# A change to a kernel

A Trainium2 kernel in raw Bass. Each change is traced through the code before it is run; then its result is given, and at the end why.

## The inputs

From the reference program:

~~~python
kernel_name = 'mk_hybrid_d1_jaxref_r8_64d692'
~~~

The reference program's inputs, by name, type and shape:

~~~text
L0_attn_a_x: float32 [16, 256, 128]
L0_attn_a_wq: float32 [128, 128]
L0_attn_a_bq: float32 [128]
L0_attn_a_wk: float32 [128, 128]
L0_attn_a_bk: float32 [128]
L0_attn_a_wv: float32 [128, 128]
L0_attn_a_bv: float32 [128]
L0_attn_a_wo: float32 [128, 128]
L0_attn_a_bo: float32 [128]
L0_attn_b_W_qkv: float32 [128, 384]
L0_attn_b_b_qkv: float32 [384]
L0_attn_b_W_proj: float32 [128, 128]
L0_attn_b_b_proj: float32 [128]
L0_ffn_Wr: float32 [128, 8]
L0_ffn_Wg: float32 [8, 128, 512]
L0_ffn_Wu: float32 [8, 128, 512]
L0_ffn_Wd: float32 [8, 512, 128]
~~~

## The kernel

This version passes the check below. Parts that the changes do not touch are left out, as marked.

~~~python
import struct
from contextlib import ExitStack
import concourse.bass as bass
from concourse import mybir
F32 = mybir.dt.float32
BF16 = mybir.dt.bfloat16
I32 = mybir.dt.int32
ALU = mybir.AluOpType
ACT = mybir.ActivationFunctionType
AX_X = mybir.AxisListType.X
P = 128
B, T, D = 16, 256, 128
H, HD = 16, 8
NBLK = B * T // P
TERMS = 6
ROWS = TERMS * HD
E, HID = 8, 512
HB = HID // P
G = 2
GBLK = NBLK // G
NT = 2 * GBLK + E - 1
CST_DESC, CST_TILE, CST_HEAD, CST_TRIU = 0, E, E + NT, E + NT + P
CST_COLS = CST_TRIU + P
TILES = G * NT
EPS = 1e-5
NEG = -3.0e38
MINUS_ONES = struct.unpack("<f", bytes([0x80, 0xBF, 0x80, 0xBF]))[0]
DEPTH_SCALE = float(12.0 ** -0.5)
PCH = 23
POS = [8 * (h // 8) + 4 * (h % 2) + (h % 8) // 2 for h in range(H)]
RING = 3
RSQRT_MAGIC = float(0x5F3759DF)
def after(eng, sem, value):
    if isinstance(value, int) and value <= 0:
        return
    eng.wait_ge(sem, value)
class Layer:
    pass
def build(nc, A, out):
    with ExitStack() as ctx:
        def sb(name, shape, dt=F32):
            return ctx.enter_context(nc.sbuf_tensor(name, shape, dt))
        def psum(name):
            return ctx.enter_context(nc.psum_tensor(name, [P, 512], F32))
        def sem(name):
            return ctx.enter_context(nc.semaphore(name))
        def dram(name, shape, dt=F32):
            return nc.dram_tensor(name, shape, dt, kind="Internal").ap()
# ... lines 49 to 76 left out
        on = sb("on", [P, D])
# ... lines 78 to 87 left out
        wg = sb("wg", [P, E * HID])
# ... lines 89 to 116 left out
        wgc = [sb(f"wgc{i}", [P, HID]) for i in range(2)]
# ... lines 118 to 142 left out
        r_sem = {n: sem("R_" + n) for n in ["xn", "T_ps", "T", "lg_ps", "lg", "d12", "e12", "pickb", "cnt_ps", "cnt",
                                            "slots", "x"]}
        r_scat = [sem(f"R_scat{g}") for g in range(G)]
        r_gat = [[sem(f"R_gat{g}{q}") for q in range(4)] for g in range(G)]
        f_sem = {n: sem("F_" + n) for n in ["T_ps", "xT", "wg", "wu", "g", "u", "silu", "h", "y_ps", "y"]}
# ... lines 148 to 150 left out
        def link(ins):
            chain[0] += 1
            ins.then_inc(s_chain, 1)
            nc.vector.wait_ge(s_chain, chain[0])
        SEMS = ["w", "w_vo", "wp", "bcol_ps", "bcol", "xs", "xT_ps", "xT", "qk_ps", "qk", "split", "scr_w", "stack",
# ... lines 156 to 158 left out
        def layer(tag, causal):
            L = Layer()
            L.tag, L.causal = tag, causal
            L.s = {n: sem(f"{tag}_{n}") for n in SEMS}
            L.w_in = sb(f"w_in{tag}", [P, 4, D])
            L.w_perm = sb(f"w_perm{tag}", [P, 2, D])
            L.b_in = sb(f"b_in{tag}", [1, 2, D])
            L.b_wide = sb(f"b_wide{tag}", [P, 2, D])
            L.b_perm = sb(f"b_perm{tag}", [1, 2, D])
            L.b_col = sb(f"b_col{tag}", [P, 2])
            L.pe_hook = L.act_hook = L.dve_hook = L.pool_hook = L.sp_hook = None
            return L
        LA = layer("A", True)
        LB = layer("B", False)
        LB.s["pT"] = LB.s["exp"]
        def kcols(L):
            return 384 if L.causal else 512
        def pe_setup(pe, L):
            s = L.s
            pe.wait_ge(s["wp"], 4)
            pe.wait_ge(s_const_dve, 2)
            for o in range(2):
                last = nc.tensor.matmul(psM[:, o:o + 1], L.b_perm[0:1, o, :], ones_row[0:1, 0:1],
                                        start=(o == 0), stop=True, skip_group_check=True)
            last.then_inc(s["bcol_ps"], 1)
# ... lines 184 to 196 left out
        def pe_qk(pe, L, j):
            s = L.s
            after(pe, s["xT"], j + 1)
            for o in range(2):
                last = nc.tensor.matmul(psM[:, o * T:(o + 1) * T], L.w_perm[:, o, :], xT[j % 3][:],
                                        start=(o == 0), stop=True, skip_group_check=True)
            last.then_inc(s["qk_ps"], 1)
        def pe_qsum(pe, L, j):
            s = L.s
            after(pe, s["col"], 4 * j + 2)
            after(pe, s["v"], j - 1)
            after(pe, s["bc"], 2 * (j - 1))
            nc.tensor.matmul(psM[:, 0:T], head_ones, absq[:],
                             start=True, stop=True, skip_group_check=True).then_inc(s["qsum_ps"], 1)
        def pe_rows(pe, L, j):
            s = L.s
            after(pe, s["col"], 4 * j + 4)
            after(pe, s["qsum"], j + 1)
            for i in range(4):
                last = nc.tensor.transpose(psM[0:1, i * P:(i + 1) * P], st[:, i:i + 1], ident[:])
            last.then_inc(s["row_ps"], 1)
# ... lines 218 to 240 left out
            def out_transposes(qb):
                for q in range(4):
                    last = nc.tensor.transpose(psN[:, q * P:(q + 1) * P], oT[:, q, qb * P:(qb + 1) * P], ident[:])
                last.then_inc(s["tO_ps"], 1)
            def out_transpose_on(qb):
                after(pe, s["on"], 2 * bO + qb + 1)
                nc.tensor.transpose(psN[:, 0:P], on[:], ident[:]).then_inc(s["onT_ps"], 1)
            def out_project(qb):
                after(pe, s["onT"], 2 * bO + qb + 1)
                nc.tensor.matmul(psN[:, P:2 * P], onT[:], L.w_in[:, 3, :], start=True, stop=True).then_inc(s["y"], 1)
            def max_transposes(b, u):
                for qb in range(2):
                    src = mxu if L.causal else mx3
                    last = nc.tensor.transpose((psM, psN)[u][0:8, qb * P:(qb + 1) * P], src[:, u, qb, :], ident[:])
                last.then_inc(s["mT"], 1)
# ... lines 256 to 259 left out
                def scores(half):
                    ps, q_, k_ = psS[par], qst[rS], kst[rS]
                    q0 = slice(half * P, half * P + P)
                    n = P if L.causal and half == 0 else T
                    c0 = (P if L.causal else T) * half
                    return nc.tensor.matmul(ps[:, c0:c0 + n], q_[r64, t, q0], k_[r64, t, 0:n],
                                            start=(half == 0), stop=True, skip_group_check=True)
                def scores_t(half):
                    ps, q_, k_ = psT[1 - par], qst[rT], kst[rT]
                    q0 = P if L.causal and half == 1 else 0
                    c0 = T * half
                    return nc.tensor.matmul(ps[:, c0:c0 + T - q0], k_[m64, t, half * P:half * P + P], q_[m64, t, q0:T],
                                            start=True, stop=True, skip_group_check=True)
# ... lines 273 to 362 left out
        def act_setup(act, L):
            act.wait_ge(L.s["bcol_ps"], 1)
            nc.scalar.activation(L.b_col[:], psM[:, 0:2], ACT.Copy).then_inc(L.s["bcol"], 1)
            act.wait_ge(L.s["bcol"], 1)
        def act_xT(act, L, j):
            after(act, L.s["xT_ps"], j + 1)
            after(act, L.s["v_ps"], j - 2)
            nc.scalar.activation(xT[j % 3][:], psM[:, 0:T], ACT.Copy).then_inc(L.s["xT"], 1)
        def act_qk(act, L, j, o):
            s = L.s
            after(act, s["qk_ps"], j + 1)
            after(act, s["split"], 4 * j)
            if not L.causal:
                after(act, s["col"], 4 * j)
            nc.scalar.activation(qk[:, o, :], psM[:, o * T:(o + 1) * T], ACT.Identity,
                                 bias=L.b_col[:, o:o + 1]).then_inc(s["qk"], 1)
        def act_abs(act, L, j):
            after(act, L.s["qk"], 2 * j + 2)
            after(act, L.s["qsum_ps"], j)
            nc.scalar.activation(absq[:], qk[:, 0, :], ACT.Abs).then_inc(L.s["col"], 1)
        def act_sum(act, L, j, i):
            s = L.s
            after(act, s["row_ps"], j)
            after(act, s["col"], 4 * j)
            src = (qk[:, 0, :], qk[:, 1, :], xT[j % 3][:])[i - 1]
            if i == 3:
                after(act, s["xT"], j + 1)
            nc.scalar.activation(junk[:, i - 1, :], src, ACT.Square if i == 1 else ACT.Abs,
                                 accum_out=st[:, i:i + 1]).then_inc(s["col"], 1)
# ... lines 392 to 396 left out
            def split_copy(i):
                after(act, s["qk"], 2 * (j + 1))
                after(act, s["scr_w"], 96 * j)
                after(act, s["split"], 4 * j + 2 * i)
                src = qk if i == 0 else rest
                nc.scalar.activation(part[:, :, i, :], src[:], ACT.Copy).then_inc(s["split"], 1)
            def high_max(b, u, ring):
                after(act, s["mT"], 2 * b + u + 1)
                after(act, s["mscr"], 16 * (2 * b + u))
                if L.causal:
                    nc.scalar.activation(mrow[0:8, 0, :], (psM, psN)[u][0:8, 0:T], ACT.Copy).then_inc(s["m1"], 1)
                else:
                    after(act, s["bc"], 2 * (b + 1))
                    nc.scalar.activation(mrow[0:8, 0, :], (psM, psN)[u][0:8, 0:T], ACT.Identity,
                                         bias=neg_shift[ring][0:8, u:u + 1]).then_inc(s["m1"], 1)
            def evac_oT(b, half):
                after(act, s["PV"], 4 * b + 2 * half + 2)
                after(act, s["tO_ps"], 2 * b)
                nc.scalar.activation(oT[:, 2 * half:2 * half + 2, :], psO[half][:].rearrange("p (a t) -> p a t", a=2),
                                     ACT.Copy).then_inc(s["oT"], 1)
            def evac_onT(qb):
                after(act, s["onT_ps"], 2 * bO + qb + 1)
                after(act, s["y"], 2 * bO + qb)
                nc.scalar.activation(onT[:], psN[:, 0:P], ACT.Copy).then_inc(s["onT"], 1)
# ... lines 421 to 458 left out
        def dve_setup(dve, L):
            s = L.s
            dve.wait_ge(s["w"], 16 * 4)
            for o in range(2):
                nc.vector.tensor_copy(L.w_perm[:, o, :].rearrange("p (a t i) -> p a t i", a=2, t=8),
                                      L.w_in[:, o, :].rearrange("p (t a i) -> p a t i", a=2, t=8)).then_inc(s["wp"], 1)
                nc.vector.tensor_copy(L.b_perm[:, o, :].rearrange("p (a t i) -> p a t i", a=2, t=8),
                                      L.b_in[:, o, :].rearrange("p (t a i) -> p a t i", a=2, t=8)).then_inc(s["wp"], 1)
        def dve_xs(dve, L, j):
            after(dve, L.s["xT_ps"], j)
            for k in range(2):
                blk = 2 * j + k
                ins = nc.vector.tensor_scalar(xs[:, k, :].unsqueeze(1), x[:, bass.ds(blk, 1), :],
                                              mean_rstd[:, bass.ds(blk, 1), 0:1].rearrange("p a b -> p (a b)"),
                                              mean_rstd[:, bass.ds(blk, 1), 1:2].rearrange("p a b -> p (a b)"),
                                              ALU.subtract, ALU.mult)
            ins.then_inc(L.s["xs"], 1)
        def dve_seed(dve, L, b):
            s = L.s
            after(dve, s["pool"], PCH * b + 2)
            nc.vector.tensor_scalar(prow[0:1, 6, :].bitcast(I32), prow[0:1, 4, :].bitcast(I32), 1, None,
                                    ALU.logical_shift_right).then_inc(s["seed"], 1)
            after(dve, s["seed"], 2 * b + 1)
            nc.vector.tensor_scalar(prow[0:1, 7, :].bitcast(I32), prow[0:1, 6, :].bitcast(I32), -1.0,
                                    RSQRT_MAGIC, ALU.mult, ALU.add).then_inc(s["seed"], 1)
        def dve_qmax(dve, L, j):
            after(dve, L.s["qsum_ps"], j + 1)
            after(dve, L.s["row_ps"], j)
            nc.vector.tensor_reduce(st[:, 0:1], psM[:, 0:T], AX_X, ALU.max).then_inc(L.s["qsum"], 1)
# ... lines 488 to 500 left out
        def dve_step(dve, L, j, c, P_, V_, S_, T_, O_):
# ... lines 502 to 504 left out
            C_ = not L.causal and 0 <= j - 1 < B
            def split_rest(i):
                after(dve, s["qk"], 2 * (j + 1))
                after(dve, s["split"], 4 * j + 2 * i + 1)
                o = part[:, :, 2, :] if i else rest[:]
                nc.vector.tensor_tensor(out=o, in0=rest[:] if i else qk[:], in1=part[:, :, i, :],
                                        op=ALU.subtract).then_inc(s["split"], 1)
            def low_max(b, u, ring):
                after(dve, s["m1"], 2 * b + u + 1)
                shift = 0.0 if L.causal else neg_shift[ring][0:8, u:u + 1]
                nc.vector.scalar_tensor_tensor(out=mrow[0:8, 1, :], in0=(psM, psN)[u][0:8, 0:T], scalar=shift,
                                               in1=mrow[0:8, 0, :], op0=ALU.add,
                                               op1=ALU.subtract).then_inc(s["m2"], 1)
            def normalise(qb):
                after(dve, s["tO_ps"], 2 * bO + qb + 1)
                after(dve, s["onT_ps"], 2 * bO + qb)
                o4 = psN[:].rearrange("p (h c) -> p h c", c=32)
                nc.vector.reciprocal(rden[:], o4[:, :, HD]).then_inc(s["rden"], 1)
                after(dve, s["rden"], 2 * bO + qb + 1)
                nc.vector.tensor_tensor(out=on[:].rearrange("p (h c) -> p h c", c=HD), in0=o4[:, :, 0:HD],
                                        in1=rden[:].unsqueeze(2).to_broadcast([P, H, HD]),
                                        op=ALU.mult).then_inc(s["on"], 1)
            def residual(qb):
                after(dve, s["y"], 2 * bO + qb + 1)
                after(dve, s["xb"], bO + 1)
                blk = x[:, bass.ds(2 * bO + qb, 1), :]
                nc.vector.tensor_tensor(out=blk, in0=blk, in1=psN[:, P:2 * P].unsqueeze(1),
                                        op=ALU.add).then_inc(s["x1"], 1)
            for h in range(H):
                if L.causal and ((h == 8 and S_) or (h == 0 and T_)):
                    b, u = (bS, 0) if h == 8 else (bT, 1)
                    after(dve, s["mx"], 16 * b + 8 * u + 8)
                    after(dve, s["mT"], 2 * b + u - 1)
                    nc.vector.tensor_tensor(out=mxu[:, u], in0=mx3[:, u, 0:2, :], in1=mx3[:, u, 0:3:2, :],
                                            op=ALU.max).then_inc(s["mxu"], 1)
                if S_:
# ... lines 541 to 549 left out
                    nc.vector.tensor_reduce(mx3[:, u, 0:n, pos:pos + 1].rearrange("p a b -> p (a b)"),
                                            psS[h % 2][:, 0:kcols(L)].rearrange("p (a k) -> p a k", a=n),
                                            AX_X, ALU.max).then_inc(s["mx"], 1)
                if h == 0 and P_:
                    dve_xs(dve, L, j)
# ... lines 555 to 593 left out
        def pool_xb(pool, L, j):
            after(pool, L.s["xs"], j + 1)
            two = x[:, 2 * j:2 * j + 2, :]
            nc.gpsimd.tensor_tensor(out=two, in0=two, in1=L.b_wide[:, 1, :].unsqueeze(1).to_broadcast([P, 2, D]),
                                    op=ALU.add).then_inc(L.s["xb"], 1)
        def pool_chain(pool, L, b):
# ... lines 600 to 614 left out
            for n, (o, a, b_, op) in enumerate(ops):
                if n > 0:
                    after(pool, s["pool"], PCH * b + n)
                if n == 6:
                    after(pool, s["seed"], 2 * (b + 1))
                nc.gpsimd.tensor_tensor(out=o, in0=a, in1=b_, op=op).then_inc(s["pool"], 1)
        def pool_split(pool, L, j):
            s = L.s
            nothing = zero[:, 0:1].unsqueeze(2).to_broadcast([P, 2, T])
            after(pool, s["qk"], 2 * (j + 1))
            after(pool, s["scr_w"], 96 * j)
            for n, (o, a, b_, op) in enumerate(((part[:, :, 0, :], qk[:], nothing, ALU.add),
                                                (rest[:], qk[:], part[:, :, 0, :], ALU.subtract),
                                                (part[:, :, 1, :], rest[:], nothing, ALU.add),
                                                (part[:, :, 2, :], rest[:], part[:, :, 1, :], ALU.subtract))):
                if n > 0:
                    after(pool, s["split"], 4 * j + n)
                nc.gpsimd.tensor_tensor(out=o, in0=a, in1=b_, op=op).then_inc(s["split"], 1)
        def pool_step(pool, L, j, c, P_, V_, S_, T_, O_):
            s = L.s
# ... lines 635 to 637 left out
            if P_:
# ... lines 639 to 641 left out
                if L.causal and j == 0:
                    for r in range(RING):
                        nc.gpsimd.memset(vp[r][:], 0.0).then_inc(s_mset, 1)
                    pool.wait_ge(s_mset, RING)
                    for r in range(RING):
                        nc.gpsimd.memset(vp[r][:, :, :, HD:HD + 1], 1.0).then_inc(s_mset, 1)
            if not L.causal and 0 <= j - 1 < B:
                pool_chain(pool, L, j - 1)
# ... lines 650 to 655 left out
            if L.causal and T_:
                for h in range(H):
                    after(pool, s["exp"], 16 * bT + h + 1)
                    d = pT[:, (h ^ 1) % 8, 0:384].rearrange("p (a k) -> p a k", a=3)[:, 0:3:2, :]
                    nc.gpsimd.affine_select(out=d, in_=d, compare_op=ALU.is_ge, fill=0.0, base=0,
                                            pattern=[[0, 2], [1, P]], channel_multiplier=-1).then_inc(s["pT"], 1)
                    if L.pool_hook:
# ... lines 663 to 678 left out
        def sp_stack(sp, L, b, o):
            s, r = L.s, b % 3
            if o == 0:
                after(sp, s["scr_w"], 96 * (b + 1))
                after(sp, s["ST"], 16 * (b - 2))
                after(sp, s_mset, 2 * RING)
            st = (qst, kst)[o]
            for par in range(2):
                sp.dma_start(st[r][64 * par:64 * par + ROWS, :, :],
                             scr_part[o, 64 * par:64 * par + 64].rearrange("(t i) r q -> (i r) t q", t=8)
                             ).then_inc(s["stack"], 16)
# ... lines 690 to 692 left out
            def max_rows(b, u, r):
                after(sp, s["m2"], 2 * b + u + 1)
                after(sp, s["mrow"], 32 * (2 * b + u))
                sp.dma_start(scr_m[u], mrow[:]).then_inc(s["mscr"], 16)
                after(sp, s["mscr"], 16 * (2 * b + u + 1))
                for par in range(2):
                    sp.dma_start(qst[r][64 * par + ROWS:64 * par + ROWS + 2, 4 * u:4 * u + 4, :],
                                 scr_m[u, 4 * par:4 * par + 4].rearrange("t k q -> k t q")).then_inc(s["mrow"], 16)
            def beside(point):
                if L.sp_hook:
                    L.sp_hook(sp, j, point)
# ... lines 704 to 718 left out
        def pipeline(step, eng, L, first=0):
            def flags(j):
                return [0 <= j < B] + [0 <= j - d < B for d in (2, 2, 3, 4)]
            for j in range(first, B + 4):
                step(eng, L, j, j % 3, *flags(j))
        def dve_ln_moments(dve, lo, hi):
            for k in range(lo, hi):
                ins = nc.vector.bn_stats(bn6[:, k, :], x[:, k, :])
            link(ins)
            for k in range(lo, hi):
                ins = nc.vector.bn_aggr(mean_rstd[:, k, :], bn6[:, k, :])
            link(ins)
        def dve_ln_stats(dve, lo, hi, done):
            dve_ln_moments(dve, lo, hi)
            dve_ln_root(lo, hi, done)
        def dve_ln_root(lo, hi, done):
            ve, y, a = (nwt[:, i, lo:hi] for i in range(3))
            link(nc.vector.tensor_scalar(ve, mean_rstd[:, lo:hi, 1], EPS, None, ALU.add))
            rsqrt(ve, y, a)
            nc.vector.tensor_copy(mean_rstd[:, lo:hi, 1], y).then_inc(done, 1)
        def rsqrt(v, y, a):
            link(nc.vector.tensor_scalar(a.bitcast(I32), v.bitcast(I32), 1, None, ALU.logical_shift_right))
            link(nc.vector.tensor_scalar(y.bitcast(I32), a.bitcast(I32), -1.0, RSQRT_MAGIC, ALU.mult, ALU.add))
            for _ in range(3):
                link(nc.vector.scalar_tensor_tensor(out=a, in0=y, scalar=-0.5, in1=y, op0=ALU.mult, op1=ALU.mult))
                link(nc.vector.tensor_tensor(out=a, in0=a, in1=v, op=ALU.mult))
                link(nc.vector.scalar_tensor_tensor(out=y, in0=a, scalar=1.5, in1=y, op0=ALU.add, op1=ALU.mult))
        def tiles_done(p, count):
            return 16 * ((count + 1 - p) // 2)
        def ffn_over(eng, l):
            eng.wait_ge(f_sem["y"], TILES * (l + 1))
            for i in range(2):
                eng.wait_ge(f_st[i], tiles_done(i, TILES * (l + 1)))
        def layer_over(eng, L):
            s = L.s
            for name, count in (("x1", 2 * B), ("y", 2 * B), ("exp", 16 * B), ("PV", 4 * B), ("oT", 2 * B),
                                ("onT", 2 * B), ("stack", 64 * B), ("mrow", 64 * B), ("v", B), ("split", 4 * B),
                                ("pT", 16 * B)):
                eng.wait_ge(s[name], count)
        def logit_bank(g, i):
            return psO[0] if g == 1 and i < 3 else psM
        AHEAD = NT + 29
        AHEAD_XS = (AHEAD, AHEAD + 2)
        AHEAD_XT = (AHEAD + 1, AHEAD + 6)
        AHEAD_QK = (AHEAD + 2, AHEAD + 7)
        AHEAD_ABS = (AHEAD + 3, AHEAD + 8)
        AHEAD_QSUM = (AHEAD + 4, AHEAD + 9)
        AHEAD_ROWS = (AHEAD + 5, AHEAD + 10)
        ROUTE_LN, ROUTE_XN, ROUTE_T, ROUTE_LG, ROUTE_PICK, ROUTE_CNT, ROUTE_SLOT = 0, 2, 3, 4, 5, 7, 8
        def dve_ln_at(dve, h, lo, done, times):
            if h < 8:
                for k in (lo + 2 * h, lo + 2 * h + 1):
                    ins = nc.vector.bn_stats(bn6[:, k, :], x[:, k, :])
                if h == 7:
                    link(ins)
            elif h < 10:
                for k in range(lo + 8 * (h - 8), lo + 8 * (h - 7)):
                    ins = nc.vector.bn_aggr(mean_rstd[:, k, :], bn6[:, k, :])
                link(ins)
            elif h == 10:
                dve_ln_root(lo, lo + GBLK, done)
                dve.wait_ge(done, times)
        def dve_tokens(dve, n, lo, hi):
            for k in range(lo, hi):
                nc.vector.tensor_scalar(xn[:, k, :], x[:, k, :], mean_rstd[:, k, 0:1], mean_rstd[:, k, 1:2],
                                        ALU.subtract, ALU.mult).then_inc(r_sem["xn"], 1)
        def pe_tokens(pe, n, i):
            g, r = n % G, r_sem
            pe.wait_ge(r["xn"], GBLK * n + 4 * i + 4)
            if i > 0:
                pe.wait_ge(r["T"], 4 * n + i)
            for m in range(4):
                last = nc.tensor.transpose(psM[:, m * P:(m + 1) * P],
                                           xn[:, g * GBLK + 4 * i + m, :], ident[:])
            last.then_inc(r["T_ps"], 1)
        def pe_logits(pe, n, i):
            g, r = n % G, r_sem
            pe.wait_ge(r["T"], 4 * n + (4 if g == 0 else i + 1))
            for m in range(4):
                k = 4 * i + m
                last = nc.tensor.matmul(logit_bank(g, i)[:, E * k:E * k + E], xnT[i][:, m * P:(m + 1) * P], wr[:],
                                        start=True, stop=True, skip_group_check=True)
            last.then_inc(r["lg_ps"], 1)
        def pe_counts(pe, n):
            r = r_sem
            pe.wait_ge(r["pickb"], n + 1)
            rhs = pickb[:].rearrange("p k e -> p (k e)")
            ps = psM
            nc.tensor.matmul(ps[:, 0:P], triu[:], rhs, start=True, stop=True, skip_group_check=True)
            nc.tensor.matmul(ps[:, P:2 * P], onesb[:], rhs, start=True, stop=True,
                             skip_group_check=True).then_inc(r["cnt_ps"], 1)
        def pe_route(pe, l, k):
            n, free = 2 * l + 1, l * TILES + k + 1
            if k in (ROUTE_T, ROUTE_LG, ROUTE_CNT):
                pe.wait_ge(f_sem["xT"], free)
            if k == ROUTE_T:
                pe_tokens(pe, n, 3)
            if k == ROUTE_LG:
                pe_logits(pe, n, 3)
            if k == ROUTE_CNT:
                pe_counts(pe, n)
            for b in range(2 if l == 0 else 0):
                if k in (AHEAD_XT[b], AHEAD_QK[b], AHEAD_QSUM[b], AHEAD_ROWS[b]):
                    pe.wait_ge(f_sem["xT"], min(free, (l + 1) * TILES))
                if k == AHEAD_XT[b]:
                    pe_xT(pe, LB, b)
                if k == AHEAD_QK[b]:
                    pe_qk(pe, LB, b)
                if k == AHEAD_QSUM[b]:
                    pe_qsum(pe, LB, b)
                if k == AHEAD_ROWS[b]:
                    pe_rows(pe, LB, b)
        def act_tokens(act, n, i):
            r = r_sem
            act.wait_ge(r["T_ps"], 4 * n + i + 1)
            after(act, r["lg_ps"], 4 * (n - 1) + i + 1)
            nc.scalar.activation(xnT[i][:], psM[:], ACT.Copy).then_inc(r["T"], 1)
        def act_weights(act, n):
            r = r_sem
            act.wait_ge(r["d12"], n + 1)
            nc.scalar.activation(e1[:], v12[:, 2, :], ACT.Exp).then_inc(r["e12"], 1)
        def act_route(act, l, k):
            if k == ROUTE_T:
                act_tokens(act, 2 * l + 1, 3)
            if k == ROUTE_CNT:
                act_weights(act, 2 * l + 1)
            for b in range(2 if l == 0 else 0):
                if k == AHEAD_XT[b]:
                    act_xT(act, LB, b)
                if k == AHEAD_QK[b]:
                    act_sum(act, LB, b, 3)
                    act_qk(act, LB, b, 0)
                    act_qk(act, LB, b, 1)
                if k == AHEAD_ABS[b]:
# ... lines 853 to 856 left out
        def dve_counts(dve, n):
            r = r_sem
            dve.wait_ge(r["cnt_ps"], n + 1)
            nc.vector.tensor_copy(counts[:], psM[:, 0:2 * P]).then_inc(r["cnt"], 1)
            dve.wait_ge(r["cnt"], n + 1)
        def dve_logits(dve, n, lo, hi, count):
            r = r_sem
            dve.wait_ge(r["lg_ps"], 4 * n + hi)
            c0, c1 = 4 * E * lo, 4 * E * hi
            nc.vector.tensor_copy(lg[:].rearrange("p k e -> p (k e)")[:, c0:c1],
                                  logit_bank(n % G, hi - 1)[:, c0:c1]).then_inc(r["lg"], 1)
            dve.wait_ge(r["lg"], count)
        def dve_route(dve, l, k):
# ... lines 870 to 883 left out
            if k == ROUTE_CNT:
                dve_counts(dve, n)
            if k == ROUTE_SLOT:
                dve_route_part(dve, n, 2)
            if ROUTE_SLOT < k <= ROUTE_SLOT + 5:
                dve_route_part(dve, n, k - ROUTE_SLOT + 2)
            for b in range(2 if l == 0 else 0):
                if k == AHEAD_QSUM[b]:
# ... lines 892 to 896 left out
        def dve_route_part(dve, n, stage):
            g = n % G
            r = r_sem
            w = wgt[g]
            shape = [P, GBLK, E]
            desc = cst[:, CST_DESC:CST_DESC + E].unsqueeze(1).to_broadcast(shape)
            def wide(a):
                return a.unsqueeze(2).to_broadcast(shape)
            if stage < 2:
                i = stage
# ... lines 907 to 942 left out
                c, d = 0, 1
                for sh in (1, 2, 4):
                    nc.vector.tensor_copy(pc[:, d, 0:sh], pc[:, c, 0:sh])
                    link(nc.vector.tensor_tensor(out=pc[:, d, sh:], in0=pc[:, c, sh:], in1=pc[:, c, :E - sh], op=ALU.add))
                    c, d = d, (2 if d == 1 else 1)
                link(nc.vector.tensor_tensor(out=pc[:, 3, :], in0=end, in1=pc[:, 0, :], op=ALU.subtract))
            if stage == 6:
                link(nc.vector.tensor_tensor(out=b[:], in0=a[:], in1=cnt, op=ALU.subtract))
                link(nc.vector.tensor_tensor(out=a[:], in0=b[:], in1=pre, op=ALU.add))
                link(nc.vector.tensor_tensor(out=b[:], in0=a[:], in1=pc[:, 3, :].unsqueeze(1).to_broadcast(shape),
                                             op=ALU.add))
                for i in range(2):
                    link(nc.vector.tensor_tensor(out=a[:], in0=b[:], in1=pick[i][:], op=ALU.mult))
                    link(nc.vector.tensor_reduce(slotf[:, i, :], a[:], AX_X, ALU.add))
            if stage == 7:
                tile0 = cst[0:1, CST_TILE:CST_TILE + NT]
                link(nc.vector.tensor_tensor(out=cmpt[:], in0=end[0:1].unsqueeze(1).to_broadcast([1, NT, E]),
                                             in1=tile0.unsqueeze(2).to_broadcast([1, NT, E]), op=ALU.is_le))
                link(nc.vector.tensor_reduce(tef[:], cmpt[:], AX_X, ALU.add))
                link(nc.vector.tensor_scalar(tef[:], tef[:], float(E - 1), float(HID), ALU.min, ALU.mult))
                nc.vector.tensor_copy(te[:, g * NT:(g + 1) * NT], tef[:]).then_inc(r["slots"], 1)
                nc.vector.tensor_copy(slot[g][:], slotf[:]).then_inc(r["slots"], 1)
        def pool_scatter(pool, n, pair):
            g, k, i = n % G, pair // 2, pair % 2
            if pair == 0:
                pool.wait_ge(r_sem["slots"], 2 * (n + 1))
            nc.gpsimd.indirect_dma_start(
                xg[g], bass.IndirectOffsetOnAxis(ap=slot[g][:, i, k:k + 1], axis=0),
                xn[:, g * GBLK + k, :], None).then_inc(r_scat[g], 16)
        def pool_gather(pool, n, pair):
            g, k, i = n % G, pair // 2, pair % 2
            if pair == 0:
                for p in range(2):
                    pool.wait_ge(f_st[p], tiles_done(p, NT * (n + 1)))
                if g == 1:
                    pool.wait_ge(r_scat[0], 16 * 2 * GBLK * (n // G + 1))
                    pool.wait_ge(r_scat[1], 16 * 2 * GBLK * (n // G + 1))
            nc.gpsimd.indirect_dma_start(
                gb[g][:, pair, :], None, eo[g],
                bass.IndirectOffsetOnAxis(ap=slot[g][:, i, k:k + 1], axis=0)).then_inc(r_gat[g][k // 4], 16)
        def pool_ffn(pool, l):
            n0 = l * TILES
            for pair in range(2 * GBLK):
                pool.wait_ge(f_sem["y"], n0 + ROUTE_SLOT + 4 + 3 * pair // 4)
                pool_scatter(pool, 2 * l + 1, pair)
            for pair in range(2 * GBLK):
                pool.wait_ge(f_sem["y"], n0 + NT + 2 * pair // 3 + 1)
                pool_gather(pool, 2 * l, pair)
            if l == 0:
                pool_xb(pool, LB, 0)
                pool_split(pool, LB, 0)
                pool_xb(pool, LB, 1)
                pool_chain(pool, LB, 0)
                pool_split(pool, LB, 1)
        def dve_add_expert(n, k, i):
            blk = x[:, bass.ds(k, 1), :]
            w = wgt[0][:, i, bass.ds(k, 1)]
            nc.vector.scalar_tensor_tensor(out=blk, in0=gb[0][:, bass.ds(2 * k + i, 1), :], scalar=w,
                                           in1=blk, op0=ALU.mult, op1=ALU.add).then_inc(r_sem["x"], 1)
        def dve_combine_0(dve, l, k):
            n = 2 * l + 1
            dve_add_expert(n, k, 0)
            dve.wait_ge(r_sem["x"], 2 * GBLK * (n - 1) + 2 * k + 1)
            dve_add_expert(n, k, 1)
        def dve_combine_1(dve, n, q):
            dve.wait_ge(r_gat[1][q], 16 * 8 * (n // G + 1))
            for i in range(2):
                for k in range(4 * q, 4 * q + 4):
                    blk = x[:, GBLK + k, :]
                    nc.vector.scalar_tensor_tensor(out=blk, in0=gb[1][:, 2 * k + i, :], scalar=wgt[1][:, i, k:k + 1],
                                                   in1=blk, op0=ALU.mult, op1=ALU.add).then_inc(r_sem["x"], 1)
                dve.wait_ge(r_sem["x"], 2 * GBLK * n + 8 * q + 4 * (i + 1))
        def tile_loop(step, eng, l, before=None, behind=None):
            for k in range(TILES + 2):
                if before is not None:
                    before(eng, l, k)
                step(eng, l, k, k % 2)
                if behind is not None:
                    behind(eng, l, k)
        def live(k, d):
            return 0 <= k + d < TILES
        def expert(eng, l, t):
            if t == NT:
                eng.wait_ge(r_sem["slots"], 4 * l + 4)
            return eng.value_load(te[0:1, t:t + 1], min_val=0, max_val=(E - 1) * HID)
        def pe_tile(pe, l, k, p):
            f, n0 = f_sem, l * TILES
            def tokens(t, p):
                after(pe, f_ld[p], 8 * (n0 + t - p) + 16)
                after(pe, f["xT"], n0 + t)
                if t == ROUTE_T + 1:
                    after(pe, r_sem["T"], 4 * (2 * l + 2))
                if t == ROUTE_LG + 1:
                    after(pe, r_sem["lg"], 3 * l + 3)
                if t == ROUTE_CNT + 1:
                    after(pe, r_sem["cnt"], 2 * l + 2)
                for b in range(2 if l == 0 else 0):
                    if t == AHEAD_XT[b] + 1:
# ... lines 1041 to 1050 left out
            if live(k, 0):
                after(pe, f["xT"], n0 + k + 1)
                after(pe, f["wg"], n0 + k + 1)
                after(pe, f["silu"], n0 + k - 1)
                for hb in range(HB):
                    cols = slice(hb * P, (hb + 1) * P)
                    last = nc.tensor.matmul(psS[p][:, cols], wgc[p][:, cols], xTt[p][:],
                                            start=True, stop=True, skip_group_check=True)
                last.then_inc(f["g"], 1)
                after(pe, f["wu"], n0 + k + 1)
                after(pe, f["h"], n0 + k - 1)
                for hb in range(HB):
                    cols = slice(hb * P, (hb + 1) * P)
                    last = nc.tensor.matmul(psT[p][:, cols], wuc[p][:, cols], xTt[p][:],
                                            start=True, stop=True, skip_group_check=True)
                last.then_inc(f["u"], 1)
            if live(k, 1):
                tokens(k + 1, 1 - p)
            if live(k, -1):
                e = expert(pe, l, k - 1)
                after(pe, f["h"], n0 + k)
                after(pe, f["y"], n0 + k - 1)
                for hb in range(HB):
                    last = nc.tensor.matmul(psN[:, 0:P], hT[1 - p][:, hb, :], wd[:, bass.ds(e + hb * P, P)],
                                            start=(hb == 0), stop=(hb == HB - 1))
                last.then_inc(f["y_ps"], 1)
        def act_tile(act, l, k, p):
            f, n0 = f_sem, l * TILES
            def tokens(t, p):
                after(act, f["T_ps"], n0 + t + 1)
                after(act, f["u"], n0 + t - 1)
                nc.scalar.activation(xTt[p][:], psM[:, 0:P], ACT.Copy).then_inc(f["xT"], 1)
            def weights(t, p):
                e = expert(act, l, t)
                after(act, f["u"], n0 + t - 1)
                nc.scalar.activation(wuc[p][:], wu[:, bass.ds(e, HID)], ACT.Copy).then_inc(f["wu"], 1)
            if k == 0:
                weights(0, 0)
                tokens(0, 0)
            if live(k, 1):
                weights(k + 1, 1 - p)
            if live(k, 0):
                after(act, f["g"], n0 + k + 1)
                after(act, f["h"], n0 + k - 1)
                nc.scalar.activation(sg[p][:], psS[p][:], ACT.Silu).then_inc(f["silu"], 1)
            if live(k, 1):
                tokens(k + 1, 1 - p)
        def dve_tile(dve, l, k, p):
            f, n0 = f_sem, l * TILES
            def weights(t, p):
                e = expert(dve, l, t)
                after(dve, f["g"], n0 + t - 1)
                nc.vector.tensor_copy(wgc[p][:], wg[:, bass.ds(e, HID)]).then_inc(f["wg"], 1)
            if k == 0:
                weights(0, 0)
            if live(k, -2):
                after(dve, f["y_ps"], n0 + k - 1)
                after(dve, f_st[p], 8 * (n0 + k - 2 - p))
                nc.vector.tensor_copy(ysb[p][:], psN[:, 0:P]).then_inc(f["y"], 1)
            if live(k, 1):
                weights(k + 1, 1 - p)
            if live(k, 0):
                after(dve, f["silu"], n0 + k + 1)
                after(dve, f["u"], n0 + k + 1)
                after(dve, f["y_ps"], n0 + k - 1)
                nc.vector.tensor_tensor(out=hT[p][:].rearrange("p a c -> p (a c)"), in0=sg[p][:], in1=psT[p][:],
                                        op=ALU.mult).then_inc(f["h"], 1)
        def sp_tile(sp, l, k, p, g_load, g_store):
            f, n0 = f_sem, l * TILES
            if k == 0:
                for t in range(2):
                    after(sp, f["T_ps"], n0)
                    sp.dma_start(xin[t][:], xg[0][t * P:(t + 1) * P, :]).then_inc(f_ld[t], 16)
            if live(k, 2):
                row0 = (k + 2 - g_load * NT) * P
                after(sp, f["T_ps"], n0 + k + 1)
                sp.dma_start(xin[p][:], xg[g_load][row0:row0 + P, :]).then_inc(f_ld[p], 16)
            if live(k, -2):
                row0 = (k - 2 - g_store * NT) * P
                after(sp, f["y"], n0 + k - 1)
                sp.dma_start(eo[g_store][row0:row0 + P, :], ysb[p][:]).then_inc(f_st[p], 16)
        block = ctx.enter_context(nc.Block())
        def load_layer(sp, L, weights, biases):
            for i, (w, b) in enumerate(zip(weights, biases)):
                done = L.s["w"] if i < 2 else L.s["w_vo"]
                sp.dma_start(L.w_in[:, i, :], w).then_inc(done, 16)
                row_ = b.rearrange("(a n) -> a n", a=1)
                sp.dma_start(L.b_in[0:1, i, :] if i < 2 else L.b_wide[:, i - 2, :],
                             row_ if i < 2 else row_.to_broadcast([P, D])).then_inc(done, 16)
        def sp_ffn(sp, l):
            def dispatched(g):
                sp.wait_ge(r_scat[g], 16 * 2 * GBLK * (l + 1))
            dispatched(0)
            if l > 0:
# ... lines 1145 to 1155 left out
        def pool_beside(l):
            s = (LA, LB)[l].s
            def hook(pool, j, h):
                if l == 1 and j < 7:
# ... lines 1160 to 1170 left out
                if l == 1 and j == 15 and h == 1:
                    pool.wait_ge(s_ln[2], 1)
                    for k in range(GBLK):
                        nc.gpsimd.tensor_scalar(xn[:, k, :], x[:, k, :], mean_rstd[:, k, 0:1], mean_rstd[:, k, 1:2],
                                                ALU.subtract, ALU.mult).then_inc(r_sem["xn"], 1)
                if l == 1 and j in (17, 18) and h == 0:
                    for i in range(H):
                        pool.wait_ge(s["exp"], 16 * (j - 3) + i + 1)
                        pool_scatter(pool, 2, 16 * (j - 17) + i)
            return hook
        def sp_beside(sp, j, point):
            experts = slice(2 * point, 2 * point + 2)
            if j in (3, 4):
                w, name = ((wg, "L0_ffn_Wg"), (wu, "L0_ffn_Wu"))[j - 3]
                sp.dma_start(w[:].rearrange("p (e h) -> p e h", e=E)[:, experts, :],
                             A[name].rearrange("e c h -> c e h")[:, experts, :]).then_inc(s_wffn, 16)
            if j == 5:
                for e in (2 * point, 2 * point + 1):
                    sp.dma_start(wd[:, e * HID:(e + 1) * HID].rearrange("p (k d) -> p k d", k=HB),
                                 A["L0_ffn_Wd"][e].rearrange("(k p) d -> p k d", p=P)).then_inc(s_wffn, 16)
            if j == 6:
# ... lines 1192 to 1206 left out
        def pe_beside(l):
            L, n = (LA, LB)[l], 2 * l
            def hook(pe, j, h):
                if (j, h) == ((1, 15), (2, 0))[l]:
# ... lines 1211 to 1222 left out
                if j == 16 and h == 8:
                    pe.wait_ge(r_sem["lg"], 3 * l + 1)
                if j == 16 and h == 11:
                    pe.wait_ge(L.s["m2"], 2 * (B - 1) - 1)
                    pe_counts(pe, n)
                    pe.wait_ge(r_sem["cnt"], n + 1)
                if j == 19 and h in (0, 2, 4):
                    if h == 0:
# ... lines 1231 to 1236 left out
                if l == 0 and j == 19 and h == 10:
                    pe.wait_ge(r_sem["slots"], 2)
                    pe_setup(pe, LB)
            return hook
        def act_beside(l):
            def hook(act, j, h):
                if j == 16 and 3 <= h < 7:
                    act_tokens(act, 2 * l, h - 3)
                if j == 16 and h == 11:
                    act_weights(act, 2 * l)
                if j == 19 and h in (1, 3, 5):
                    act_tokens(act, 2 * l + 1, h // 2)
                if l == 0 and j == 19 and h == 14:
                    act_setup(act, LB)
            return hook
        def dve_beside(l):
            n = 2 * l
            def hook(dve, j, h):
# ... lines 1255 to 1273 left out
                if j == 14:
                    if h == 0:
                        dve.wait_ge((LA, LB)[l].s["x1"], GBLK)
                    dve_ln_at(dve, h, 0, s_ln[n], 1)
                if l == 0 and j == 15 and h % 4 == 1:
# ... lines 1279 to 1291 left out
                if j == 18 and h in (6, 8):
                    if h == 6:
                        dve.wait_ge((LA, LB)[l].s["x1"], NBLK - 4)
                        dve_ln_stats(dve, GBLK, NBLK - 4, s_ln[n + 1])
                        dve.wait_ge(s_ln[n + 1], 1)
                    else:
                        dve_tokens(dve, n + 1, GBLK, NBLK - 4)
                if l == 0 and j == 18 and h == 15:
                    dve_setup(dve, LB)
            return hook
        LA.sp_hook = sp_beside
        for l, L in enumerate((LA, LB)):
            L.pe_hook, L.act_hook, L.dve_hook, L.pool_hook = pe_beside(l), act_beside(l), dve_beside(l), pool_beside(l)
        def dve_behind(dve, l, k):
# ... lines 1306 to 1317 left out
        def dve_ln_tail(dve, l, i):
            if i == 0:
                dve.wait_ge(r_sem["x"], 2 * GBLK * (2 * l + 1))
            for h in ((0, 1, 2, 3, 4), (5, 6, 7, 8), (9, 10))[i]:
                dve_ln_at(dve, h, 0, s_lnB, 1)
        @block.sync
        def _(sp):
            sp.dma_start(x[:, 0:4, :], x_dram[:, 0:4, :]).then_inc(s_xin, 16)
            load_layer(sp, LA, [A["L0_attn_a_w" + c] for c in "qkvo"], [A["L0_attn_a_b" + c] for c in "qkvo"])
            sp.dma_start(x[:, 4:GBLK, :], x_dram[:, 4:GBLK, :]).then_inc(s_xrest, 16)
            sp.dma_start(x[:, GBLK:, :], x_dram[:, GBLK:, :]).then_inc(s_xlast, 16)
            sp.dma_start(cst[:], A["const"]).then_inc(s_cst, 16)
            pipeline(sp_step, sp, LA)
            sp_ffn(sp, 0)
            pipeline(sp_step, sp, LB, 2)
            sp_ffn(sp, 1)
            sp.wait_ge(r_sem["x"], 2 * GBLK * 3)
            sp.dma_start(out_dram[:, 0:GBLK, :], x[:, 0:GBLK, :]).then_inc(s_out, 16)
            for q in range(4):
                lo = GBLK + 4 * q
                sp.wait_ge(r_sem["x"], 2 * GBLK * 3 + 8 * (q + 1))
                sp.dma_start(out_dram[:, lo:lo + 4, :], x[:, lo:lo + 4, :]).then_inc(s_out, 16)
            sp.wait_ge(s_out, 16 * 5)
        @block.gpsimd
        def _(pool):
            nc.gpsimd.memset(ident[:], 0.0).then_inc(s_const, 1)
            nc.gpsimd.memset(trib[:], 0.0).then_inc(s_const, 1)
            pool.wait_ge(s_const, 2)
            nc.gpsimd.affine_select(out=ident[:], in_=ident[:], compare_op=ALU.not_equal, fill=1.0, base=0,
                                    pattern=[[-1, P]], channel_multiplier=1).then_inc(s_const, 1)
            nc.gpsimd.affine_select(out=trib[:], in_=trib[:], compare_op=ALU.is_ge, fill=NEG, base=0,
                                    pattern=[[-1, P]], channel_multiplier=1).then_inc(s_const, 1)
            for r in range(RING):
                if r == 0:
                    nc.gpsimd.memset(zero[:], 0.0).then_inc(s_zero, 1)
                ins = nc.gpsimd.memset(kst[r][:].rearrange("p t q -> p (t q)").bitcast(F32), MINUS_ONES)
            pipeline(pool_step, pool, LA)
            pool_ffn(pool, 0)
            pool.wait_ge(s_half, 2)
# ... lines 1357 to 1361 left out
        def _(act):
            act_setup(act, LA)
            pipeline(act_step, act, LA)
            for l in range(2):
                layer_over(act, (LA, LB)[l])
                act.wait_ge(r_sem["slots"], 4 * l + 2)
                tile_loop(act_tile, act, l, before=act_route)
                if l == 0:
                    ffn_over(act, 0)
                    act.wait_ge(r_sem["x"], 2 * GBLK)
                    pipeline(act_step, act, LB, 2)
        @block.vector
        def _(dve):
# ... lines 1375 to 1379 left out
            nc.vector.tensor_copy(identb[:], ident[:]).then_inc(s_const_dve, 1)
            dve_setup(dve, LA)
            pipeline(dve_step, dve, LA)
            for l in range(2):
                layer_over(dve, (LA, LB)[l])
                dve_logits(dve, 2 * l + 1, 0, 3, 3 * l + 2)
                dve.wait_ge(r_sem["slots"], 4 * l + 2)
                tile_loop(dve_tile, dve, l, before=dve_route, behind=dve_behind)
                if l == 0:
# ... lines 1389 to 1392 left out
        def _(pe):
            pe.wait_ge(s_const, 4)
            pe_setup(pe, LA)
            pipeline(pe_step, pe, LA)
            for l in range(2):
                layer_over(pe, (LA, LB)[l])
                pe.wait_ge(r_sem["slots"], 4 * l + 2)
                pe.wait_ge(LB.s["bcol"], 1)
                tile_loop(pe_tile, pe, l, before=pe_route)
                if l == 0:
                    ffn_over(pe, 0)
                    pipeline(pe_step, pe, LB, 2)
def constants():
    import numpy as np
    c = np.zeros((P, CST_COLS), np.float32)
    c[:, CST_DESC:CST_DESC + E] = E - np.arange(E)
    c[:, CST_TILE:CST_TILE + NT] = P * np.arange(NT)
    p = np.arange(P)
    c[:, CST_HEAD:CST_HEAD + P] = p[:, None] // HD == p[None, :] // HD
    c[:, CST_TRIU:CST_TRIU + P] = p[:, None] < p[None, :]
    return c
_INS = ['L0_attn_a_x', 'L0_attn_a_wq', 'L0_attn_a_bq', 'L0_attn_a_wk', 'L0_attn_a_bk', 'L0_attn_a_wv',
        'L0_attn_a_bv', 'L0_attn_a_wo', 'L0_attn_a_bo', 'L0_attn_b_W_qkv', 'L0_attn_b_b_qkv',
        'L0_attn_b_W_proj', 'L0_attn_b_b_proj', 'L0_ffn_Wr', 'L0_ffn_Wg', 'L0_ffn_Wu', 'L0_ffn_Wd']
_OUTS = [((16, 256, 128), 'float32')]
def kernel(**inputs):
# ... lines 1419 to 1424 left out
    for name in _INS:
        a = _np.ascontiguousarray(inputs[name])
        arrays[f"in_{name}"] = a
        args[name] = nc.dram_tensor(f"in_{name}", a.shape, _mybir.dt.from_np(a.dtype), kind="ExternalInput").ap()
    arrays["in_const"] = constants()
    args["const"] = nc.dram_tensor("in_const", (P, CST_COLS), F32, kind="ExternalInput").ap()
    shape, dtype = _OUTS[0]
    out = nc.dram_tensor("out_0", shape, _mybir.dt.from_np(_np.dtype(dtype)), kind="ExternalOutput").ap()
# ... lines 1433 to 1436 left out
~~~

## The check

Each version is built for the chip and then run in the instruction-level simulator with its race detector on. The run must end, and the outputs must be finite and agree with the reference within bounds. A version can fail by a data race, a semaphore race, a deadlock, NaN or inf, wrong values, a read of memory that it has not written, or a refusal by the build. The simulator fills memory that was never written with NaN and refuses most reads of bytes that still belong to an earlier tile. The race detector takes semaphore waits and drains, with what follows from them, as order. Queue order serves between TensorE's matmuls and transposes, except in the row-tile case below; on another engine it does not order a compute instruction's write after an earlier compute instruction's read, whatever the distance. It also counts as data races, when nothing orders them, two engines on one PSUM bank and 32-partition quadrant, reads included; two matmuls from different row tiles of one tiling mode into one bank and quadrant; and two Pool instructions in which different Q7 cores both read or both write the same 16 partitions, the cores being counted from each operand's start partition. A wait on an engine's compute instruction covers its earlier compute instructions. Most reads of SBUF or PSUM bytes last written under another tensor's name are refused, padding included.

## Change 1, to the kernel above

~~~diff
--- before.py
+++ after.py
@@ -807,6 +807,7 @@
             nc.tensor.matmul(ps[:, 0:P], triu[:], rhs, start=True, stop=True, skip_group_check=True)
             nc.tensor.matmul(ps[:, P:2 * P], onesb[:], rhs, start=True, stop=True,
                              skip_group_check=True).then_inc(r["cnt_ps"], 1)
+        POOL_COPIES = ROUTE_SLOT + 5
         def pe_route(pe, l, k):
             n, free = 2 * l + 1, l * TILES + k + 1
             if k in (ROUTE_T, ROUTE_LG, ROUTE_CNT):
@@ -982,6 +983,12 @@
                 bass.IndirectOffsetOnAxis(ap=slot[g][:, i, k:k + 1], axis=0)).then_inc(r_gat[g][k // 4], 16)
         def pool_ffn(pool, l):
             n0 = l * TILES
+            pool.wait_ge(r_sem["slots"], 4 * l + 2)
+            pool.wait_ge((LA, LB)[l].s["mx"], 16 * B)
+            for t in range(POOL_COPIES):
+                e = expert(pool, l, t)
+                after(pool, f_sem["g"], n0 + t - 1)
+                nc.gpsimd.tensor_copy(wgc[t % 2][:], wg[:, bass.ds(e, HID)]).then_inc(f_sem["wg"], 1)
             for pair in range(2 * GBLK):
                 pool.wait_ge(f_sem["y"], n0 + ROUTE_SLOT + 4 + 3 * pair // 4)
                 pool_scatter(pool, 2 * l + 1, pair)
@@ -1098,6 +1105,8 @@
         def dve_tile(dve, l, k, p):
             f, n0 = f_sem, l * TILES
             def weights(t, p):
+                if t < POOL_COPIES:
+                    return
                 e = expert(dve, l, t)
                 after(dve, f["g"], n0 + t - 1)
                 nc.vector.tensor_copy(wgc[p][:], wg[:, bass.ds(e, HID)]).then_inc(f["wg"], 1)
~~~

### Trace

1. The diff, by hunk.
 - `POOL_COPIES = ROUTE_SLOT + 5` is 8 + 5 = 13, a Python constant.
 - `pool_ffn` gains waits on `slots` (4l+2) and `mx` (16·B = 256), then 13 register loads from `te` and 13 Pool copies `wg` -> `wgc[t % 2]`, each adding 1 to `f_sem["wg"]`.
 - `dve_tile.weights` returns early for t < 13, dropping VectorE's register load, its `g` wait, its copy and its increment. Tiles 13 to 77 stay on VectorE.

2. Legality. Operands are fp32 `[128, 512]` in SBUF, with no PSUM, so GpSimd may run `tensor_copy`. The dynamic slice is bounded by `max_val=(E - 1) * HID` = 3584, and 3584 + 512 = 4096 = `E * HID`. No buffer is added.

3. Is `te` written before Pool loads it? Tiles 0..12 lie in the g = 0 half (NT = 39). `nc.vector.tensor_copy(te[...]).then_inc(r["slots"], 1)` precedes the slot copy that gives 4l+2, so the new wait covers it. The g = 1 half is other bytes, and t == NT is never reached by Pool.

4. Is `wg` loaded before Pool reads it? Its DMA adds to `s_wffn`. The wait on that semaphore is in omitted lines, so this cannot be settled from the print and carries no weight.

5. Does copying over `wgc` overtake the matmuls? Copy t waits `after(pool, f_sem["g"], n0 + t - 1)`. For t = 0 and 1 in layer 0 nothing earlier used the buffer. For t = 2, g >= 1 means tile 0 is done with `wgc[0]`. For layer 1, n0 = 78: t = 0 needs g >= 77, so tile 76 is done; t = 1 needs 78, so tile 77 is done. The buffer reuse is closed by that line.

6. Does Pool's place in the program make a cycle? Copies 0 and 1 need no matmul of this layer; copy 12 needs tile 10. Scatter comes afterwards, and its `slots` and `y` waits do not feed the first 13 tiles. Pool reaches `pool_ffn` after `pipeline(pool_step, ...)`, and `mx` reaches 256 in the same pipeline phase on VectorE. No cycle appears.

7. Does PE lose order with VectorE's reads of `psS` now that early `wg` increments come from Pool? Pool waits `mx` 256, the last attention reduction of those banks, before copy 0. `layer_over` also has PE wait `x1` 2·B. Closed.

8. Is `f["wg"]` still a count with one order of increments? PE waits `after(pe, f["wg"], n0 + k + 1)`. For k = 0..11 only Pool can add: a middle trip, k = 6, waits 7 and Pool's seventh copy supplies it. At the layer's end VectorE's tile 77 brings 78, and Pool's layer-1 additions start behind `mx` of LB, long after.

9. The handover at 12 and 13, layer 0. Pool copy 12 waits g >= 11 and adds the thirteenth count. VectorE issues `weights(13, 1)` at k = 12, before that trip's `silu` and `u` waits. It waits g >= 12, then copies into `wgc[1]` and adds one. g = 12 means tile 11 finished, which needed wg >= 12, so Pool copies 0..11 are complete. Copy 12 is not among them.

10. Does another VectorE wait cover copy 12? Trip k = 12 begins with `after(dve, f["y_ps"], n0 + k - 1)`, value 11, tile 10. Trip 11 ended on `silu`, `u` at 12 and `y_ps` at 10. All concern tiles up to 11. The printed `dve_route` call at k = 12 is a VectorE-only routing stage; its omitted lines and `dve_behind` are not guessed at. On the printed lines, VectorE's increment and Pool's thirteenth are unordered.

11. Consequence: with wg at 12, either Pool's copy 12 or VectorE's copy 13 can make it 13. PE's wait for tile 12, `wg >= 13`, can be met by either. If VectorE wins, PE reads `wgc[0]` while Pool still writes tile 12's gate weights. Layer 1 repeats this at 91 (78 + 13). Each engine runs its own stream, so nothing but a semaphore could order them, and the Trainium skill's overview page says engines synchronise only through semaphores.

12. Weighing. Buffer reuse, `te` and progress hold up. The handover breaks the single ordered count: two engines add to `wg` without order across PE's threshold 13. In usual timing Pool, released one tile earlier, adds first, so values would likely be right, but the detector judges order. An unordered read of `wgc[0]` is the attendant data race; the ambiguous wait comes first. The forecast is a semaphore race.

Verdict before the run: it fails with a semaphore race (chance of passing: 6 in 100).

### Result

The version failed with a semaphore race.

~~~text
SemaphoreRace: DVE (I-12383) increments semaphore 143:F_wg from 13 to 14 and is not ordered after PE (I-21164)'s wait for it >= 13, which can be met by Pool (I-2459) (incremented it to 13) and also by this update: on hardware the wait may pass after either.
~~~

## Trying a fix

Steps 9 to 11 found this: VectorE's copy 13, the DVE update from 13 to 14, is not ordered after Pool's copy 12, which raised F_wg to 13, nor after PE's wait for 13. VectorE must wait for Pool's thirteenth increment; each layer needs it.

~~~diff
--- before.py
+++ after.py
@@ -1108,4 +1108,6 @@
                 if t < POOL_COPIES:
                     return
+                if t == POOL_COPIES:
+                    dve.wait_ge(f["wg"], n0 + POOL_COPIES)
                 e = expert(dve, l, t)
                 after(dve, f["g"], n0 + t - 1)
~~~

VectorE now waits for 13 in layer 0 and 91 in layer 1, so its increments follow those PE counts. Pool's copy 12 needs only `g` at `n0 + 11`, already required by VectorE's earlier trip, so no cycle appears. Pool's layer-1 additions follow VectorE's layer-0 ones through `mx`. The remaining risk is a fault hidden after the handover or in left-out lines, judged small. Chance of passing: 88 in 100.

The patched version passed the check.

The run confirms that the wait orders the handover; the patched version was not run on a chip. It cures the fault, giving up only the overlap of VectorE's copy 13 with Pool's copy 12. The first error had named layer 0 alone; the pass covers both. "needs only `g` at `n0 + 11`" is false: copy 12 also stands behind Pool's `slots` and `mx` waits, which do not depend on copy 13.

## Why change 1 failed

The deciding rule is the message's: a wait that different updates can meet may pass after either. An increment that a `>=` wait like this one does not count is safe when ordered after the wait or after the increments that the wait counted. Before the change VectorE made all the `f_sem["wg"]` increments, in its own order.

A chip could compute wrong values: the Trainium skill's overview page says engines run in parallel and synchronise only through semaphores, so PE could read `wgc[0]` before Pool finished tile 12 (not run). In the simulated order Pool came first.

The trace in hindsight. The forecast was right, and steps 9 to 11 decided it.

Step 4 left the `wg` load open on omitted lines; the patched version's pass shows no fault there. Step 10 left `dve_route` and `dve_behind` aside; the first result settles that nothing there orders the two increments.

To carry over. When part of a loop's copies moves to another engine that adds to the same semaphore, check at the handover that the second engine's first increment is ordered after the first engine's last, or after the consumer's wait that counts that last one. An order after the consumer's earlier tiles alone is not enough.
